# A change to a kernel

A Trainium2 kernel in raw Bass. Each change is traced through the code before it is run; then its result is given, and at the end why.

## The inputs

From the reference program:

~~~python
kernel_name = 'mk_decoder_preln_d1_seqx_r8_6795c0'
~~~

The reference program's inputs, by name, type and shape:

~~~text
x: float32 [128, 64, 128]
ctx_1024: float32 [128, 64, 128]
mask_BxS2_if1: int32 [128, 64]
L0_attn_Wq: float32 [128, 128]
L0_attn_Wk: float32 [128, 128]
L0_attn_Wv: float32 [128, 128]
L0_attn_Wo: float32 [128, 128]
L0_ffn_ln_scale: float32 [128]
L0_ffn_ln_bias: float32 [128]
L0_ffn_gate_w: float32 [8, 128]
L0_ffn_Wg: float32 [8, 128, 256]
L0_ffn_Wu: float32 [8, 128, 256]
L0_ffn_Wd: float32 [8, 256, 128]
L0_ffn_sWg: float32 [128, 256]
L0_ffn_sWu: float32 [128, 256]
L0_ffn_sWd: float32 [256, 128]
~~~

## The kernel

This version passes the check below. Parts that the changes do not touch are left out, as marked.

~~~python
import numpy as np
import concourse.bass as bass
from concourse import mybir
from contextlib import ExitStack
F32 = mybir.dt.float32
BF16 = mybir.dt.bfloat16
F32R = mybir.dt.float32r
I32 = mybir.dt.int32
ALU = mybir.AluOpType
ACT = mybir.ActivationFunctionType
AX = mybir.AxisListType.X
P = 128
SEQS, T, D = 128, 64, 128
TOKENS = SEQS * T
H, DH = 16, 8
HALF = DH // 2
TILES = TOKENS // P
GT = 4
GROUPS = TILES // GT
GS = GT * P // T
GN = GT * P
R, C = 8, 2
NP = GS // 2
RH = R // 2
PN = 2 * R * T
TQ = T // 2
QUARTERS = [(s, q) for s in range(2) for q in (0, TQ)]
E9 = DH + 1
BEHIND = 4
RING = 4
E, INTER, TOP = 8, 256, 2
CH = INTER // P
LN_EPS, DEN_EPS, TOP_EPS = 1e-5, 1e-6, 1e-5
SCALE = DH ** -0.5
MASKED = -1e9 / SCALE
NEVER = -3e38
# ... lines 37 to 43 stand in the diff
SEGS = NPART * E
PART_TILES = [(TOP * GN * n + E * (P - 1)) // P for n in PART_END]
TILE_MAX = PART_TILES[-1]
REGION = TOKENS + P
# ... lines 48 to 54 stand in the diff
def batch_of(g):
# ... lines 56 to 61 stand in the diff
    return first_sent(s - 1)
def early_steps():
    steps = []
    for n, ready in enumerate(PART_TILES[:-1]):
        for _ in range(PARTS[n]):
            steps.append(max(ready + UNROLL - 1, steps[-1] + SUM_EVERY if steps else 0))
    return steps
SUM_AT = early_steps()
LOAD_STEPS = max(TILE_MAX, SUM_AT[-1] + 1)
ROW = D + 2
NOWHERE = 1 << 20
LAG = 6
PAD_BEHIND = 12
E_RING = 6
TILE_BITS = 7
C_STEPS = 18
X_FIRST = 4 * GT
ROW_SLOTS = 4
B_LOADS = 4
SET_ZERO, SET_DVE = 9, 7
Y_RING = 4
SB_ALIGN = 32
CONST = {"ident": P, "late": T, "cos": HALF, "turn": C * HALF, "row": RH, "half": C, "order": E, "before": P,
         "region": E, "place": GT * TOP, "upto": E * E, "share": C, "tile": HALVES, "tile_at": HALVES, "expert_step": SEGS}
CONST_AT = dict(zip(CONST, np.cumsum([0, *CONST.values()])[:-1].tolist()))
CONST_N = sum(CONST.values())
def shape_constants():
    c = np.zeros((P, CONST_N), np.float32)
    def part(name):
        return c[:, CONST_AT[name]:CONST_AT[name] + CONST[name]]
    p = np.arange(P)
    part("ident")[:] = np.eye(P)
    part("late")[:] = np.where((p % T)[:, None] < np.arange(T)[None, :], NEVER, 0.0)
    inv = np.float32(10000.0) ** (-np.arange(HALF, dtype=np.float32) / np.float32(HALF))
    ang = (p % T).astype(np.float32)[:, None] * inv[None, :].astype(np.float32)
    part("cos")[:] = np.cos(ang)
    part("turn")[:] = np.concatenate([-np.sin(ang), np.sin(ang)], axis=1)
    part("row")[:] = (p // DH % RH)[:, None] == np.arange(RH)[None, :]
    part("half")[:] = (p // T)[:, None] == np.arange(C)[None, :]
    part("order")[:] = np.arange(E, 0, -1)[None, :]
    part("before")[:] = p[:, None] < p[None, :]
    part("region")[:] = np.arange(E)[None, :] * REGION
    n = np.arange(GT * TOP)
    part("place")[:] = p[:, None] * GT * TOP + n[None, :]
    part("share")[:] = np.where((p % C)[:, None] == np.arange(C)[None, :], MASKED, 0.0)
    part("upto")[:] = np.tril(np.ones((E, E))).reshape(1, -1)
    numbers = p[:, None] + P * np.arange(HALVES)[None, :]
    part("tile")[:] = numbers
    part("tile_at")[:] = P * numbers
    part("expert_step")[:] = np.diff([*(n % E for n in range(SEGS)), E - 1])[None, :]
# ... lines 112 to 114 left out
def since(g, first):
    return not isinstance(g, int) or g >= first
def decoder_block(nc, x, ctx, mask, wq, wk, wv, wo, ln_scale, ln_bias, gate_w, wg, wu, wd, swg, swu, swd,
                  consts, out):
    routed = nc.dram_tensor("routed", [ROWS, ROW], F32, kind="Internal").ap()
    mixed = nc.dram_tensor("mixed", [TOP * TOKENS, D], F32, kind="Internal").ap()
    with ExitStack() as stack:
        def sb(name, shape, dt=F32):
            room_of[name] = -(-nc.sbuf_base // SB_ALIGN) * SB_ALIGN
            return stack.enter_context(nc.sbuf_tensor(name, shape, dt))
        def in_room_of(other, name, shape, dt, after=0):
# ... lines 126 to 129 left out
        banks = [pair[:, n * 512:(n + 1) * 512] for pair in (pair_x, pair_y) for n in range(2)]\
            + [stack.enter_context(nc.psum_tensor(f"bank{n}", [P, 512], F32)) for n in range(4, 8)]
# ... lines 132 to 134 left out
        X = sb("X", [P, TILES, D])
# ... lines 136 to 144 left out
        before = sb("before", [P, P], BF16)
        ones = sb("ones", [P, P], BF16)
# ... lines 147 to 154 left out
        ident, late, cos, turn, row, halves, order = (
            const(n) for n in ("ident", "late", "cos", "turn", "row", "half", "order"))
# ... lines 157 to 164 left out
        a_xnT = sb("a_xnT", [P, GN])
# ... lines 166 to 168 left out
        qT = sb("qT", [P, 2, GN])
        KQ = sb("KQ", [P, E * 2 * INTER])
        Kt, Qt = (KQ[:, n * 2 * GN:(n + 1) * 2 * GN].rearrange("p (m n) -> p m n", m=2) for n in range(2))
# ... lines 172 to 176 left out
        a_yT = sb("a_yT", [P, GN])
# ... lines 178 to 185 left out
        maskB = sb("maskB", [P, GN], I32)
        ctxT = sb("ctxT", [P, 2, GN])
# ... lines 188 to 196 left out
        c_row = sb("c_row", [P, ROW_SLOTS, GT, TOP, ROW])
# ... lines 198 to 200 left out
        c_min = sb("c_min", [P, TOP, BT])
        c_pick = sb("c_pick", [P, TOP, BT, E])
        c_sel = sb("c_sel", [P, BT, E], BF16)
        c_m = sb("c_m", [P, BT])
        c_best = sb("c_best", [P, TOP + 1, BT])
        c_hit = sb("c_hit", [P, TOP + 1, BT, E])
        c_e = c_hit[:, TOP]
        c_idx = sb("c_idx", [P, ROW_SLOTS, GT, TOP], I32)
        c_place = sb("c_place", [P, GT, TOP])
        c_base = sb("c_base", [P, SEGS])
# ... lines 211 to 213 left out
        def for_lists(name, shape, dt=F32):
            at = sum(list_room.values())
# ... lines 216 to 236 left out
        s_h = Vblk[:, :, :, :, :, :].rearrange("p m b r c e -> p (m b r c e)")[:, 0:2 * CH * GN]\
# ... lines 238 to 241 left out
        f_x = in_room_of("ExT", "f_x", [P, UNROLL, ROW], F32)
        f_xT_hi = in_room_of("phi", "f_xT_hi", [P, 3, P], F32R)
        f_xT_lo = in_room_of("qT", "f_xT_lo", [P, 3, P], F32R)
        s_x_hi = in_room_of("qk", "s_x_hi", [P, 2, GN], F32R)
        s_x_lo = in_room_of("rot", "s_x_lo", [P, 2, GN], F32R)
        shared_up_hi = in_room_of("a_xn", "shared_up_hi", [P, 2, INTER], F32R)
        shared_up_lo = in_room_of("a_xnT", "shared_up_lo", [P, 2, INTER], F32R)
        f_sg, f_h, f_hT = (room[:, n * 3 * INTER:(n + 1) * 3 * INTER].rearrange("p (m i) -> p m i", i=INTER)
                           for room, n in ((qk[:, :], 0), (rot[:, :], 0), (Am[:].rearrange("p m i s r n -> p (m i s r n)"), 0)))
        f_y = in_room_of("Ex", "f_y", [P, UNROLL, D], F32)
        y_rooms = (Cblk[:].rearrange("p m b i c r q e -> p (m b i c r q e)"), Kblk[:].rearrange("p m s r n -> p (m s r n)"))
        y_in = [y_rooms[u // 2][:, u % 2 * TOP * GN:(u % 2 + 1) * TOP * GN] for u in range(Y_RING)]
        names = """w_in g_in x_in0 x_in1 x_in2 con_in s_in m_in ffw_in set_z set_ps set_cp set_gT set_g set_ps2 set_d
            a_st a_ag ac_pw ac_rsd a_xnd a_xnT_ps a_xnTd a_qk_ps a_qkd a_v_ps a_vd a_r2 a_r1 a_mn a_ex a_ph
            a_qT_ps a_kT_ps a_qb a_s a_am a_av a_rc a_yd a_yT_ps a_yTd a_o a_x1
            b_st b_ag b_mn bc_pw b_rsd b_xnd b_qT_ps b_qcd b_in b_cT_ps b_cTd b_bi b_kb b_cb b_s b_mx b_sb
            b_e b_eT_ps b_eTd b_av b_rc b_qt b_yd
            c_st c_ag c_xf c_cp c_var c_xfT_ps c_xfTd c_lg_ps c_lgd c_ch c_ex c_seld
            c_ps c_posd c_read c_idxd c_put c_next c_tick c_sc0 c_sc1 c_sc2 c_sc3
            t_ch t_all t_T t_done t_spare t_padded
            s_xh s_xl s_up s_si s_hd s_dn s_ac
            f_xT_ps f_xTd f_xTl w_hi w_lo f_up f_si f_hd f_hT_ps f_hTd f_dn f_yd
            y_ad y_sum y_st""".split()
        S = {n: stack.enter_context(nc.semaphore(n)) for n in names}
        c_sc = [S["c_sc0"], S["c_sc1"], S["c_sc2"], S["c_sc3"]]
        f_in = [stack.enter_context(nc.semaphore(f"f_in{u}")) for u in range(UNROLL)]
        f_out = [stack.enter_context(nc.semaphore(f"f_out{u}")) for u in range(UNROLL)]
        y_ld = [stack.enter_context(nc.semaphore(f"y_ld{u}")) for u in range(Y_RING)]
        block = stack.enter_context(nc.Block())
        tok = x.rearrange("(t s) k d -> (s k) t d", s=2)
        tok_out = out.rearrange("(t s) k d -> (s k) t d", s=2)
        ctx_v = ctx.rearrange("b k d -> k b d")
        ctx_p = ctx.rearrange("(t s) k d -> (s k) t d", s=2)
        mixed_v = mixed.rearrange("(g p n) d -> g p (n d)", p=P, n=GT * TOP)
        def group(i):
            return bass.ds(i * GT, GT)
        def out_bank(h):
            return FRONT1 if h + 1 < GROUPS else A_O
        def steps(step):
            for s in range(-3, GROUPS):
                step(s, s % 2)
        def pair_before(g, j):
            return (g, j - 1) if j else (g - 1, NP - 1)
        def s_before(s, n):
            return isinstance(s, int) and s < n
        def routed_slots(slot):
            for n in range(TILE_MAX + LAG):
                slot(*divmod(n, UNROLL))
        def tile_of(t, u, back):
            n = t * UNROLL + u - back
            return divmod(n, UNROLL) if 0 <= n < TILE_MAX else None
        def turns_of(u, tiles):
            return len(range(u, tiles, UNROLL))
        @block.sync
        def _(sp):
            sp.dma_start(X[:, 0:GT, :], tok[:, 0:GT, :]).then_inc(S["x_in0"], 16)
            sp.dma_start(con[:, :], consts).then_inc(S["con_in"], 16)
            for n, w in enumerate((wq, wk, wv, wo)):
# ... lines 300 to 303 left out
            sp.dma_start(X[:, GT:X_FIRST, :], tok[:, GT:X_FIRST, :]).then_inc(S["x_in1"], 16)
            def load_ctx(j):
                sp.dma_start(ctxP[:, :, :], ctx_p[:, group(j), :]).then_inc(S["b_in"], 16)
                for half in range(2):
                    sp.dma_start(ctxD[half * T:(half + 1) * T, :, :],
                                 ctx_v[:, bass.ds(j * GS, GS), :]).then_inc(S["b_in"], 16)
                sp.dma_start(maskB[:, :], mask[bass.ds(j * GS, GS), :].rearrange("b k -> (b k)")
                             .rearrange("(o n) -> o n", o=1).to_broadcast([P, GN])).then_inc(S["b_in"], 16)
            for half in range(2):
                sp.dma_start(mask_rows[half * T:(half + 1) * T, :, :], mask.rearrange("(n p) k -> p n k", p=T))\
                    .then_inc(S["m_in"], 16)
            load_ctx(0)
            sp.dma_start(X[:, X_FIRST:TILES, :], tok[:, X_FIRST:TILES, :]).then_inc(S["x_in2"], 16)
            for n, w in enumerate((swg, swu)):
# ... lines 318 to 321 left out
            sp.dma_start(routed[SPARE_AT:ROWS, :].rearrange("(n p) f -> p n f", p=P),
                         pad[:, :].rearrange("p (o f) -> p o f", o=1).to_broadcast([P, SPARE, ROW]))\
# ... lines 324 to 332 left out
            for n, w in enumerate((wg, wu)):
# ... lines 334 to 337 left out
            def pad_lists():
                for e in range(E):
                    at = sp.value_load(t_pad[0:1, e:e + 1], min_val=e * REGION, max_val=(e + 1) * REGION - P)
                    sp.dma_start(routed[bass.ds(at, P), :], pad[:, :]).then_inc(S["t_padded"], 16)
            def load_tile(n):
                t, u = divmod(n, UNROLL)
# ... lines 344 to 346 left out
                sp.dma_start(f_x[:, u, :], routed[bass.ds(at, P), :]).then_inc(f_in[u], 16)
            def load_mixed(i):
                u = i % Y_RING
                if i >= Y_RING:
                    sp.wait_ge(S["y_sum"], i - Y_RING + 1)
                sp.dma_start(y_in[u], mixed_v[i]).then_inc(y_ld[u], 16)
            def store(i):
                sp.wait_ge(S["y_sum"], i + 1)
                sp.dma_start(tok_out[:, group(i), :], X[:, group(i), :]).then_inc(S["y_st"], 16)
# ... lines 356 to 359 left out
            sp.wait_ge(S["t_padded"], 16 * E)
            sp.wait_ge(S["t_spare"], 16)
            for m in range(ROW_SLOTS):
                sp.wait_ge(c_sc[m], 16 * GT * TOP * len(range(m, GROUPS, ROW_SLOTS)))
            for n in range(UNROLL):
                load_tile(n)
            for n in range(UNROLL, LOAD_STEPS):
                if n < TILE_MAX:
                    load_tile(n)
                if n in SUM_AT:
                    i = SUM_AT.index(n)
                    if i + 1 in (1, *(end + 1 for end in PART_END)):
                        for u in range(UNROLL):
                            sp.wait_ge(f_out[u], 16 * turns_of(u, PART_TILES[sum(end <= i for end in PART_END)]))
                    load_mixed(i)
                    if i >= 3:
                        store(i - 3)
            for i in range(EARLY - 3, EARLY):
# ... lines 378 to 386 stand in the diff
                for _ in range(n):
                    pe.matmul(banks[3][:, :].rearrange("p (o n) -> p o n", n=P), ones[:, :],
                              ones[:, :].rearrange("p (o n) -> p o n", o=1).to_broadcast([P, 512 // P, P]),
                              start=True, stop=True)
            pe.wait_ge(S["set_z"], 3)
            idle_products(12)
            pe.wait_ge(S["con_in"], 16)
            pe.wait_ge(S["w_in"], 4 * 16)
            for n in range(4):
                ins = pe.transpose(banks[0][:, n * D:(n + 1) * D], a_xn[:, n, :], ident)
            ins.then_inc(S["set_ps"], 1)
            idle_products(11)
            pe.wait_ge(S["set_cp"], 2)
            def gate_T():
                pe.wait_ge(S["g_in"], 3 * 16)
                pe.transpose(banks[1][:, 0:E], b_xn[0:E, 0, :], ident[0:E, 0:E]).then_inc(S["set_gT"], 1)
            def gate_bias():
                pe.wait_ge(S["set_z"], 1)
# ... lines 405 to 417 left out
            def a_project(f, h):
# ... lines 419 to 423 left out
                for m, bank in enumerate((FRONT1, FRONT0)):
                    for t in range(2):
                        n = 2 * m + t
                        ins = pe.matmul(banks[bank][:, t * 2 * D:(t + 1) * 2 * D], a_xnT[:, n * P:(n + 1) * P],
# ... lines 428 to 438 left out
            def turned_T(bank, a):
                v = rot[:, :].rearrange("p (t a d) -> p t a d", t=GT, a=2)
                w = phi[:, :].rearrange("p (t a d) -> p t a d", t=GT, a=2)
                for t in range(GT):
                    out_t = banks[bank][:, t * P:(t + 1) * P]
# ... lines 444 to 456 left out
            def a_k_T(f, h, d):
                pe.wait_ge(S["a_r1"], f + 1)
                pe.wait_ge(S["a_r2"], 2 * f + 2)
                if on(d) and batch_of(d):
                    pe.wait_ge(S["c_read"], 2 * batch_number(d) + 2)
# ... lines 462 to 464 left out
            def a_mask_first(a, j):
# ... lines 466 to 474 left out
                for i in range(2):
                    half = slice(i * T, (i + 1) * T)
                    pe.matmul(banks[i][:, :].rearrange("p (r n) -> p r n", n=T), never[half].rearrange("p c n -> p (c n)"),
                              query[half, :].rearrange("p (o n) -> p o n", o=1).to_broadcast([T, 2 * RH, T]),
# ... lines 479 to 486 left out
            def b_mask_of(b, j):
                n, row = divmod(GS * b + 2 * j, T)
                for i in range(2):
                    half = slice(i * T, (i + 1) * T)
                    pe.matmul(banks[2 + i][:, :].rearrange("p (s r n) -> p s r n", s=2, r=RH),
                              couple[half, row // 2:row // 2 + 1].to_broadcast([T, P]),
                              bias[half, n, :, :].rearrange("p s (r n) -> p s r n", r=1).to_broadcast([T, 2, RH, T]),
                              start=True, stop=False)
            def quarter_scores(first_bank, stationary, moving, j, s, q, half, par):
                rows = slice(q * DH * RH, (q + 1) * DH * RH)
                return pe.matmul(banks[first_bank + q // C][half * T:(half + 1) * T, s * RH * T:(s + 1) * RH * T],
                                 stationary[rows, par, (2 * j + s) * T:(2 * j + s + 1) * T], moving[rows, j, s, :, :],
# ... lines 499 to 602 left out
                if on(h):
                    pe.wait_ge(S["a_x1"], h + 1)
                else:
                    pe.wait_ge(S["b_qcd"], GROUPS)
                    pe.wait_ge(S["c_xfTd"], c)
                for t in range(GT):
                    ins = pe.transpose(banks[FRONT1][:, t * P:(t + 1) * P], c_row[:, c % ROW_SLOTS, t, 0, 0:D], ident)
                ins.then_inc(S["c_xfT_ps"], 1)
            def c_logits(c, f, d):
                if on(f):
                    pe.wait_ge(S["a_ph"], 2 * f + 2)
                else:
                    pe.wait_ge(S["c_lgd"], c)
                    pe.wait_ge(S["c_read"], 2 * batch_number(c))
                pe.wait_ge(S["c_xfTd"], c + 1)
                for t in range(GT):
                    ins = pe.matmul(banks[FRONT0][:, t * E:(t + 1) * E], xfT[:, c * GN + t * P:c * GN + (t + 1) * P], gateT[:, :],
                                    start=True, stop=True)
# ... lines 621 to 626 stand in the diff
                bank = banks[FRONT0]
# ... lines 628 to 635 stand in the diff
                pe.wait_ge(S["t_all"], 1)
                for kind in range(2):
                    for half in range(HALVES):
                        at = (kind * HALVES + half) * P
                        ins = pe.transpose(banks[FRONT1][0:1, at:at + P], t_all[:, kind, half:half + 1], ident)
                ins.then_inc(S["t_T"], 1)
            def s_up(i, c):
                if i == 0 and c == 0:
                    pe.wait_ge(S["s_in"], 3 * 16)
                    pe.wait_ge(S["w_lo"], 1)
                    pe.wait_ge(S["a_yd"], 2 * GROUPS)
                    pe.wait_ge(S["b_sb"], NP * GROUPS)
                elif i == 0:
                    pe.wait_ge(S["b_eTd"], NP * GROUPS)
                pe.wait_ge(S["s_xl"], i + 1)
                if i:
                    pe.wait_ge(S["s_hd"], CH * (i - 1) + c + 1)
                for m in range(2):
                    for n, (w_part, x_part) in enumerate(((shared_up_hi, s_x_hi), (shared_up_hi, s_x_lo),
# ... lines 655 to 671 left out
            def step(s, par):
# ... lines 673 to 707 left out
                if on(d) and batch_of(d):
# ... lines 709 to 792 left out
            def tile_T(t, u):
                n = t * UNROLL + u
# ... lines 795 to 807 left out
            def load_expert(t, u):
                pe.reg_load(experts[(t * UNROLL + u) % E_RING], tile_entry(1, t * UNROLL + u))
            def expert_of(tile):
                return pe.snap(experts[(tile[0] * UNROLL + tile[1]) % E_RING], min_val=0, max_val=E - 1)
            def tile_up(t, u, e):
                n = t * UNROLL + u
# ... lines 814 to 816 left out
                for k, (x_part, w_part) in enumerate(((f_xT_hi, wup_hi), (f_xT_lo, wup_hi), (f_xT_hi, wup_lo))):
                    ins = pe.matmul(banks[F_UP[n % 2]][:, :], x_part[:, u % 3, :],
                                    w_part[:, bass.ds(e, 1), :, :].rearrange("p o m i -> p (o m i)"),
                                    start=(k == 0), stop=(k == 2))
                ins.then_inc(S["f_up"], 1)
            def hidden_T(t, u):
                pe.wait_ge(S["f_hd"], t * UNROLL + u + 1)
                if t * UNROLL + u == 1:
                    pe.wait_ge(S["s_ac"], GROUPS - 1)
                for c in range(CH):
                    ins = pe.transpose(banks[F_HT[(t * UNROLL + u) % 2]][:, c * P:(c + 1) * P],
                                       f_h[:, u % 3, c * P:(c + 1) * P], ident)
                ins.then_inc(S["f_hT_ps"], 1)
            def tile_down(t, u, e):
                n = t * UNROLL + u
# ... lines 832 to 836 left out
                for c in range(CH):
                    ins = pe.matmul(banks[F_O[n % 2]][:, 0:D], f_hT[:, u % 3, c * P:(c + 1) * P],
                                    wdn[:, bass.ds(e, 1), c, :].rearrange("p o d -> p (o d)"),
                                    start=(c == 0), stop=(c == CH - 1))
                ins.then_inc(S["f_dn"], 1)
            def slot(t, u):
                ready, oldest = tile_of(t, u, 2), tile_of(t, u, LAG)
                if tile_of(t, u, 0) and t * UNROLL + u >= FIRST_TILES:
# ... lines 845 to 856 left out
        def _(act):
# ... lines 858 to 867 left out
            def x_tile(i):
                return lambda t: X[:, bass.ds(i * GT + t, 1), :].rearrange("p o d -> p (o d)")
# ... lines 870 to 876 left out
            def a_qk_evac(f):
                if since(f, 1):
                    act.wait_ge(S["a_ph"], 2 * f)
                for m, bank in enumerate((FRONT1, FRONT0)):
                    act.wait_ge(S["a_qk_ps"], 2 * f + m + 1)
                    act.copy(qk[:, m * GN:(m + 1) * GN], banks[bank][:, :]).then_inc(S["a_qkd"], 1)
            def a_v_evac(f, par):
# ... lines 884 to 888 left out
                for c in range(C):
                    rows = slice(c * T, (c + 1) * T)
                    act.copy(Vblk[rows, par, :, :, c, 0:DH],
                             banks[FRONT1][rows, :].rearrange("p (b r e) -> p b r e", r=R, e=DH))\
                        .then_inc(S["a_vd"], 1)
            def a_exp(f):
                for m, (bank, s_T) in enumerate(((FRONT1, S["a_qT_ps"]), (FRONT0, S["a_kT_ps"]))):
                    act.wait_ge(s_T, f + 1)
                    act.activation(qk[:, m * GN:(m + 1) * GN], banks[bank][:, :], ACT.Relu, scale=-1.0)\
# ... lines 898 to 936 left out
            def c_norm(c, par):
                slot = c % ROW_SLOTS
                if since(c, ROW_SLOTS):
                    act.wait_ge(c_sc[slot], 16 * TOP * GT * (c // ROW_SLOTS))
                rs, nm = (c_rs, c_nm) if c + 1 < GROUPS else (a_rs, a_nm)
                normalise(x_tile(c), rs, nm, lambda t: c_row[:, slot, t, 0, 0:D], S["ac_rsd"], c + 6, S["c_xf"])
            def c_norm_evac(c, par):
                act.wait_ge(S["c_xfT_ps"], c + 1)
                act.copy(xfT[:, c * GN:(c + 1) * GN], banks[FRONT1][:, :]).then_inc(S["c_xfTd"], 1)
# ... lines 946 to 948 left out
            def c_exp(c):
                n = len(batch_of(c)) * GT
                act.wait_ge(S["c_ch"], C_STEPS * batch_number(c) + 3)
                act.activation(c_e[:, 0:n, :], c_q[:, 0:n, :], ACT.Exp, scale=-1.0).then_inc(S["c_ex"], 1)
            def s_high(i):
# ... lines 954 to 958 left out
                act.copy(s_x_hi[:, i % 2, :], xfT[:, i * GN:(i + 1) * GN]).then_inc(S["s_xh"], 1)
# ... lines 960 to 968 left out
            def step(s, par):
# ... lines 970 to 1023 left out
                if on(c) and batch_of(c):
# ... lines 1025 to 1075 left out
                    if i >= 7 and i - 6 < E:
                        w_high(i - 6)
            steps(step)
            drain()
            def tile_T_evac(t, u):
                n = t * UNROLL + u
                act.wait_ge(S["f_xT_ps"], n + 1)
                if since(t, 1) or u >= 3:
                    act.wait_ge(S["f_up"], n - 2)
                act.copy(f_xT_hi[:, u % 3, :], banks[F_X[n % 2]][:, 0:P]).then_inc(S["f_xTd"], 1)
            def tile_silu(t, u):
                act.wait_ge(S["f_up"], t * UNROLL + u + 1)
                act.activation(f_sg[:, u % 3, :], banks[F_UP[(t * UNROLL + u) % 2]][:, 0:INTER], ACT.Silu).then_inc(S["f_si"], 1)
            def tile_end(t, u):
                act.wait_ge(S["f_dn"], t * UNROLL + u + 1)
                act.activation(f_y[:, u, :], banks[F_O[(t * UNROLL + u) % 2]][:, 0:D], ACT.Copy, scale=f_x[:, u, D:D + 1]).then_inc(S["f_yd"], 1)
            def slot(t, u):
                for stage, back in ((tile_T_evac, 0), (tile_silu, 2), (tile_end, LAG)):
                    tile = tile_of(t, u, back)
# ... lines 1095 to 1103 stand in the diff
            pool.memset(pad[:, :], 0.0).then_inc(S["set_z"], 1)
            pool.memset(ones[:, :], 1.0).then_inc(S["set_z"], 1)
            pool.memset(minus_half[:, :], -0.5).then_inc(S["set_z"], 1)
            pool.memset(epsilon[:, :], LN_EPS).then_inc(S["set_z"], 1)
            pool.memset(minus_one[:, :], -1.0).then_inc(S["set_z"], 1)
            pool.memset(Vblk[:, :, :, :, :, :], 0.0).then_inc(S["set_z"], 1)
            pool.memset(Cblk[:], 0.0).then_inc(S["set_z"], 1)
            def carry_wait(u):
                return pool.tensor_tensor(tick[:, u:u + 1], minus_half[:, 0:1], minus_half[:, 0:1], ALU.add)
            rows = row.rearrange("p (s r o) -> p s r o", s=1, o=1).to_broadcast([P, 2, RH, T])
            def a_c_rsqrt(e, c):
                lo, hi = (0 if on(e) else GT), (2 * GT if on(c) else GT)
                n = e + 1
                if on(e):
                    pool.wait_ge(S["a_ag"], GT * e + GT)
                    if e:
                        pool.wait_ge(S["a_xnd"], GT * e)
                if on(c):
                    pool.wait_ge(S["c_ag"], GT * c + GT)
# ... lines 1123 to 1125 left out
                pool.tensor_tensor(rs, ac_mv[:, lo:hi, 1], epsilon[:, lo:hi], ALU.add).then_inc(S["ac_pw"], 1)
# ... lines 1127 to 1131 left out
            def c_last_rsqrt():
                c = GROUPS - 1
                pool.wait_ge(S["a_ag"], GT * GROUPS + GT)
                pool.tensor_tensor(a_rs, a_mv[:, :, 1], epsilon[:, 0:GT], ALU.add).then_inc(S["ac_pw"], 1)
# ... lines 1136 to 1145 left out
                pool.tensor_tensor(b_rs, b_rs, epsilon[:, 0:GT], ALU.add).then_inc(S["c_var"], 1)
                pool.wait_ge(S["c_var"], 3 * c + 3)
                pool.tensor_tensor(b_rs, b_rs, minus_half[:, 0:GT], ALU.pow).then_inc(S["bc_pw"], 1)
            def b_c_rsqrt(h, c):
# ... lines 1150 to 1162 left out
                if on(h):
                    pool.tensor_tensor(b_rs, b_mv[:, :, 1], epsilon[:, 0:GT], ALU.add).then_inc(S["b_mn"], 1)
                if on(c):
                    pool.wait_ge(S["c_var"], 3 * c + 2)
                    pool.tensor_tensor(c_rs2, c_rs2, epsilon[:, 0:GT], ALU.add).then_inc(S["c_var"], 1)
# ... lines 1168 to 1174 left out
            def build(dst, src, j):
                both = src[:, 2 * j * T:2 * (j + 1) * T].rearrange("p (s r n) -> p s r n", s=2, r=1)
                return pool.tensor_tensor(dst[:, j, :, :, :], both.to_broadcast([P, 2, RH, T]), rows, ALU.mult)
# ... lines 1178 to 1189 left out
            def a_rope(f):
# ... lines 1191 to 1195 left out
                for half in range(2):
                    pool.tensor_tensor(dst[:, :, half, :], src[:, :, 1 - half, :],
                                       turn[:, half * HALF:(half + 1) * HALF].rearrange("p (o f) -> p o f", o=1)
                                       .to_broadcast([P, GT * 2 * H, HALF]),
                                       ALU.mult).then_inc(S["a_r2"], 1)
            def c_destination(d, par):
# ... lines 1202 to 1209 left out
                pool.tensor_scalar(c_place[:, :, :], c_place[:, :, :], float(TOP * GN), None, ALU.add).then_inc(S["c_next"], 1)
            def c_scatter(d, par, k):
# ... lines 1212 to 1219 left out
                t, n = divmod(k, TOP)
                pool.indirect_dma_start(routed[:, :], bass.IndirectOffsetOnAxis(ap=c_idx[:, d % ROW_SLOTS, t, n:n + 1], axis=0),
# ... lines 1222 to 1240 left out
            def step(s, par):
                e, f, a, h, b, c, d = s + 2, s + 1, s, s - 1, s - 2, s - 3, s - BEHIND
                odd = 1 - par
                sent, first = rest_sent(s), first_sent(s)
# ... lines 1245 to 1283 left out
                if first is not None:
                    values_of_a(a, 2)
                    c_scatter(first, par, 0)
                if on(f):
                    a_block(f, 1, odd)
            def drain():
                last, before_last, none = GROUPS - 1, GROUPS - 2, GROUPS
                odd, even = last % 2, before_last % 2
                def send(d, first, end):
                    for k in range(first, end):
# ... lines 1294 to 1330 left out
                for n in range(GT):
                    send(before_last, TOP * n, TOP * n + TOP)
                    if n < GT - 1:
                        split_weights(3 + n)
                for n in range(GT):
                    send(last, TOP * n, TOP * n + TOP)
# ... lines 1337 to 1341 left out
            for m in range(2):
                for c in range(C):
                    mark = halves[:, c:c + 1].rearrange("p (a o) -> p a o", o=1)
                    pool.tensor_copy(Vblk[:, m, :, :, c, DH], mark.to_broadcast([P, GS, R]))
                    for q in range(2):
                        mark = halves[:, q:q + 1].rearrange("p (a o) -> p a o", o=1)
                        ins = pool.tensor_copy(Cblk[:, m, :, :, c, :, q, DH],
                                               mark.rearrange("p (b i) r -> p b i r", i=1).to_broadcast([P, GS, 2, RH // 2]))
# ... lines 1350 to 1357 left out
            def tile_scatter(t, u):
                pool.wait_ge(S["f_yd"], t * UNROLL + u + 1)
                pool.indirect_dma_start(mixed[:, :],
                                        bass.IndirectOffsetOnAxis(ap=f_x[:, u, D + 1:D + 2].bitcast(I32), axis=0),
                                        f_y[:, u, :], None, bounds_check=TOP * TOKENS - 1, oob_is_err=False)\
                    .then_inc(f_out[u], 16)
            def slot(t, u):
                tile = tile_of(t, u, LAG)
# ... lines 1366 to 1369 left out
        def _(dve):
# ... lines 1371 to 1378 left out
            def x_tile(i):
                return lambda t: X[:, bass.ds(i * GT + t, 1), :].rearrange("p o d -> p (o d)")
# ... lines 1381 to 1383 left out
            def a_rotate(f):
                dve.wait_ge(S["a_qkd"], 2 * f + 2)
                n = GT * 2 * H * 2
                dve.tensor_tensor(rot[:, :].rearrange("p (n f) -> p n f", f=HALF),
                                  qk[:, :].rearrange("p (n f) -> p n f", f=HALF),
                                  cos.rearrange("p (o f) -> p o f", o=1).to_broadcast([P, n, HALF]), ALU.mult)\
# ... lines 1390 to 1397 left out
            def a_feature(f, par):
# ... lines 1399 to 1402 left out
                for m, (bank, dst) in enumerate(((FRONT1, qT[:, par, :]), (FRONT0, Kt[:, par, :]))):
                    dve.scalar_tensor_tensor(dst, banks[bank][:, :], 0.0, qk[:, m * GN:(m + 1) * GN], ALU.max, ALU.add)\
                        .then_inc(S["a_ph"], 1)
            def a_divide(g, m):
# ... lines 1407 to 1412 left out
                dve.scalar_tensor_tensor(a_y[:, 2 * m:2 * m + 2, :].rearrange("p t (n e) -> p t n e", e=DH),
                                         a_rec[:, :, :].rearrange("p t (n o) -> p t n o", o=1).to_broadcast([P, 2, H, DH]),
                                         1.0 / DEN_EPS, num[:, :, :, 0:DH], ALU.min, ALU.mult).then_inc(S["a_yd"], 1)
            def a_residual(h):
                dve.wait_ge(S["a_o"], h + 1)
                xs = X[:, group(h), :]
                dve.tensor_tensor(xs, xs, banks[out_bank(h)][:, :].rearrange("p (t d) -> p t d", t=GT), ALU.add)\
# ... lines 1420 to 1430 left out
            def b_shift(b, j):
# ... lines 1432 to 1437 left out
                dve.tensor_tensor(Ex[:, j % 2].rearrange("p i s r n -> p (i s r) n"), scores,
                                  mx[:, j % 2, :].rearrange("p (r o) -> p r o", o=1).to_broadcast([P, 2 * R, T]),
                                  ALU.subtract).then_inc(S["b_sb"], 1)
            def b_divide(g, m):
# ... lines 1442 to 1446 left out
                dve.tensor_tensor(quotient, quotient,
                                  b_rec[:, :, :].rearrange("p t (n o) -> p t n o", o=1).to_broadcast([P, 2, H, DH]),
                                  ALU.mult).then_inc(S["b_qt"], 1)
                dve.wait_ge(S["b_qt"], 2 * g + m + 1)
                xs = X[:, bass.ds(g * GT + 2 * m, 2), :].rearrange("p t (n e) -> p t n e", e=DH)
                dve.tensor_tensor(xs, xs, quotient, ALU.add).then_inc(S["b_yd"], 1)
# ... lines 1453 to 1459 left out
            def per_token(v, n):
                return v[:, 0:n].rearrange("p (t o) -> p t o", o=1).to_broadcast([P, n, E])
            def per_expert(v, n):
                return v.rearrange("p (o e) -> p o e", o=1).to_broadcast([P, n, E])
            def c_chain(c):
# ... lines 1465 to 1467 left out
                return len(batch_of(c)) * GT, chain
            def c_softmax(c):
# ... lines 1470 to 1475 left out
                if batch_of(c):
# ... lines 1477 to 1482 left out
            def c_first(d):
# ... lines 1484 to 1488 left out
                chain(dve.scalar_tensor_tensor(c_t[:, 0:n, :], pick, TAKEN, q, ALU.mult, ALU.add), 7)
            def c_second(d):
# ... lines 1491 to 1497 left out
                dve.tensor_tensor(c_sel[:, 0:n, :], c_pick[:, 0, 0:n, :], pick, ALU.add).then_inc(S["c_seld"], 1)
            def slots_of(d):
                slot, n = batch_of(d)[0] % ROW_SLOTS, len(batch_of(d))
                return slice(slot, slot + n)
            def c_weights(d):
                n, chain = c_chain(d)
                dve.wait_ge(S["c_ex"], batch_number(d) + 1)
                dve.wait_ge(S["c_idxd"], batch_number(d) + 1)
                chain(dve.tensor_tensor(c_hit[:, 0:TOP, 0:n, :], c_pick[:, :, 0:n, :],
                                        c_e[:, 0:n, :].rearrange("p (o t) e -> p o t e", o=1).to_broadcast([P, TOP, n, E]),
                                        ALU.mult), 13)
                chain(dve.tensor_reduce(c_best[:, :, 0:n], c_hit[:, :, 0:n, :], AX, ALU.add), 14)
                m = c_m[:, 0:n]
                chain(dve.scalar_tensor_tensor(m, c_best[:, TOP, 0:n], TOP_EPS, c_best[:, 0, 0:n], ALU.mult, ALU.add), 15)
                chain(dve.tensor_tensor(m, m, c_best[:, 1, 0:n], ALU.add), 16)
                chain(dve.reciprocal(m, m), 17)
                chain(dve.tensor_tensor(c_row[:, slots_of(d), :, :, D].rearrange("p s t n -> p n (s t)"), c_best[:, 0:TOP, 0:n],
                                        m.rearrange("p (o t) -> p o t", o=1).to_broadcast([P, TOP, n]), ALU.mult),
                      C_STEPS)
            def c_index(d):
                n, b = len(batch_of(d)) * GT, batch_number(d)
# ... lines 1519 to 1535 stand in the diff
            def link(ins):
                links[0] += 1
                ins.then_inc(S["t_ch"], 1)
# ... lines 1539 to 1545 stand in the diff
                                       c_base[:, :].rearrange("p (n e) -> p n e", e=E), region, ALU.subtract))
                link(dve.tensor_scalar(t_int[:, :], t_cnt[:, :], float(P - 1), None, ALU.add))
                link(dve.tensor_scalar(t_int[:, :], t_int[:, :], TILE_BITS, None, ALU.arith_shift_right))
                link(dve.memset(t_cum[:, 0, :], 0.0))
                link(dve.tensor_copy(t_cum[:, 1:NPART + 1, :].rearrange("p n e -> p (n e)"), t_int[:, :]))
                link(dve.tensor_tensor(t_nt[:, :, :], t_cum[:, 1:NPART + 1, :], t_cum[:, 0:NPART, :], ALU.subtract))
            def tiles_per_expert():
                upto = const("upto").rearrange("p (o a b) -> p o a b", o=1, b=E)
                link(dve.tensor_tensor(t_sq[:, :, :, :], upto.to_broadcast(by_list),
                                       t_nt[:, :, :].rearrange("p n (o e) -> p n o e", o=1).to_broadcast(by_list),
                                       ALU.mult))
                link(dve.tensor_reduce(t_end[:, :, :], t_sq[:, :, :, :], AX, ALU.add))
                link(dve.tensor_reduce(t_before[:, :], t_cum[:, 0:NPART, :], AX, ALU.add))
                link(dve.tensor_tensor(t_end[:, :, :], t_end[:, :, :],
                                       t_before[:, :].rearrange("p (n o) -> p n o", o=1).to_broadcast([P, NPART, E]), ALU.add))
            def tiles():
                ends = t_end[:, :, :].rearrange("p n e -> p (n e)")
                region = const("region").rearrange("p (n e) -> p n e", n=1).to_broadcast([P, NPART, E])
                at = t_at[:, 0:SEGS].rearrange("p (n e) -> p n e", e=E)
                link(dve.tensor_tensor(at, t_cum[:, 1:NPART + 1, :], t_end[:, :, :], ALU.subtract))
                link(dve.scalar_tensor_tensor(at, at, float(P), region, ALU.mult, ALU.add))
                link(dve.tensor_scalar(t_at[:, SEGS:SEGS + 1], ends[:, SEGS - 1:SEGS], float(-P), float(SPARE_AT), ALU.mult, ALU.add))
                link(dve.tensor_tensor(t_step[:, :], t_at[:, 1:SEGS + 1], t_at[:, 0:SEGS], ALU.subtract))
            def tile_rows():
                ends = t_end[:, :, :].rearrange("p n e -> p (n e)")
                by_half = [P, HALVES, SEGS]
                def per_half(v):
                    return v.rearrange("p (o s) -> p o s", o=1).to_broadcast(by_half)
                number = const("tile").rearrange("p (h o) -> p h o", o=1).to_broadcast(by_half)
# ... lines 1575 to 1577 left out
                link(dve.tensor_reduce(t_all[:, 0, :], t_sel[:, :, :], AX, ALU.add))
                link(dve.tensor_tensor(t_all[:, 0, :], t_all[:, 0, :], const("tile_at"), ALU.add))
                dve.tensor_reduce(t_all[:, 1, :], t_ge[:, :, :], AX, ALU.add).then_inc(S["t_all"], 1)
# ... lines 1581 to 1583 left out
            def s_low(i):
# ... lines 1585 to 1587 left out
                dve.tensor_tensor(s_x_lo[:, i % 2, :], xfT[:, i * GN:(i + 1) * GN], s_x_hi[:, i % 2, :], ALU.subtract)\
# ... lines 1589 to 1593 left out
            def s_add(i):
                dve.wait_ge(S["s_dn"], i + 1)
                xs = X[:, group(i), :]
                dve.tensor_tensor(xs, xs, banks[S_O[i % 2]][:, :].rearrange("p (t d) -> p t d", t=GT), ALU.add)\
                    .then_inc(S["s_ac"], 1)
            def step(s, par):
                e, f, a, h, b, c, d = s + 2, s + 1, s, s - 1, s - 2, s - 3, s - BEHIND
                odd = 1 - par
                if on(d) and batch_of(d):
# ... lines 1603 to 1609 left out
                if on(d) and batch_of(d):
# ... lines 1611 to 1624 left out
                if on(d) and batch_of(d):
# ... lines 1626 to 1628 left out
                if on(d) and batch_of(d):
# ... lines 1630 to 1642 left out
            def drain():
# ... lines 1644 to 1667 left out
                for i in range(GROUPS):
# ... lines 1669 to 1698 left out
                    if i == 10:
                        tiles()
# ... lines 1701 to 1710 left out
            dve.tensor_copy(before[:, :], const("before")).then_inc(S["set_d"], 1)
            dve.tensor_copy(never[:, :, :], late.rearrange("p (o n) -> p o n", o=1).to_broadcast([P, C, T]))\
                .then_inc(S["set_d"], 1)
            dve.tensor_tensor(query[:, :], ident[:, 0:T], ident[:, T:2 * T], ALU.add).then_inc(S["set_d"], 1)
            dve.wait_ge(S["set_d"], 4)
            one_of_two = query[:, :].rearrange("p (m c) -> p c m", c=C)
            dve.tensor_tensor(couple[:, :], one_of_two[:, 0], one_of_two[:, 1], ALU.add).then_inc(S["set_d"], 1)
            dve.tensor_copy(c_base[:, 0:E], const("region")).then_inc(S["set_d"], 1)
# ... lines 1719 to 1721 left out
            def tile_low(t, u):
                n = t * UNROLL + u
                dve.wait_ge(S["f_xTd"], n + 1)
                if since(t, 1) or u >= 3:
                    dve.wait_ge(S["f_up"], n - 2)
                dve.tensor_tensor(f_xT_lo[:, u % 3, :], banks[F_X[n % 2]][:, 0:P], f_xT_hi[:, u % 3, :], ALU.subtract)\
                    .then_inc(S["f_xTl"], 1)
            def hidden(t, u):
                dve.wait_ge(S["f_si"], t * UNROLL + u + 1)
                dve.tensor_tensor(f_h[:, u % 3, :], f_sg[:, u % 3, :], banks[F_UP[(t * UNROLL + u) % 2]][:, INTER:2 * INTER],
                                  ALU.mult).then_inc(S["f_hd"], 1)
            def hidden_evac(t, u):
                dve.wait_ge(S["f_hT_ps"], t * UNROLL + u + 1)
                dve.tensor_copy(f_hT[:, u % 3, :], banks[F_HT[(t * UNROLL + u) % 2]][:, 0:INTER]).then_inc(S["f_hTd"], 1)
            def mixed_sum(i, o):
                u = i % Y_RING
                xs = X[:, group(i), :]
                mine = y_in[u].rearrange("p (t o d) -> p o t d", t=GT, o=TOP)[:, o]
                if o == 0:
                    dve.wait_ge(y_ld[u], 16 * (i // Y_RING + 1))
                    dve.tensor_tensor(xs, xs, mine, ALU.add).then_inc(S["y_ad"], 1)
# ... lines 1743 to 1748 stand in the diff
                    if tile:
                        stage(*tile)
# ... lines 1751 to 1762 stand in the diff
def kernel(**inputs):
    import numpy as _np
    import concourse.bacc as _bacc
    from concourse import mybir as _mybir
    from concourse.bass_utils import run_bass_kernel_spmd as _run
    nc = _bacc.Bacc("TRN2", target_bir_lowering=False, num_devices=1)
    arrays, args = {}, []
    for name in _INS:
        a = _np.ascontiguousarray(inputs[name])
        arrays[f"in_{name}"] = a
        args.append(nc.dram_tensor(f"in_{name}", a.shape, _mybir.dt.from_np(a.dtype), kind="ExternalInput").ap())
    a = shape_constants()
    arrays["shape_constants"] = a
    args.append(nc.dram_tensor("shape_constants", a.shape, _mybir.dt.from_np(a.dtype), kind="ExternalInput").ap())
    args.append(nc.dram_tensor("block_out", (SEQS, T, D), _mybir.dt.float32, kind="ExternalOutput").ap())
    decoder_block(nc, *args)
    r = _run(nc, [arrays], core_ids=[0])
    return r.results[0]["block_out"]
~~~

## The check

Each version is built for the chip and then run in the instruction-level simulator with its race detector on. The run must end, and the outputs must be finite and agree with the reference within bounds. A version can fail by a data race, a semaphore race, a deadlock, NaN or inf, wrong values, a read of memory that it has not written, or a refusal by the build. The simulator fills memory that was never written with NaN and refuses most reads of bytes that still belong to an earlier tile. The race detector takes semaphore waits and drains, with what follows from them, as order. Queue order serves between TensorE's matmuls and transposes, except in the row-tile case below; on another engine it does not order a compute instruction's write after an earlier compute instruction's read, whatever the distance. It also counts as data races, when nothing orders them, two engines on one PSUM bank and 32-partition quadrant, reads included; two matmuls from different row tiles of one tiling mode into one bank and quadrant; and two Pool instructions in which different Q7 cores both read or both write the same 16 partitions, the cores being counted from each operand's start partition. A wait on an engine's compute instruction covers its earlier compute instructions. Most reads of SBUF or PSUM bytes last written under another tensor's name are refused, padding included.

## Change 1, to the kernel above

~~~diff
--- before.py
+++ after.py
@@ -37,7 +37,7 @@
 TAKEN = 3e38
 UNROLL = 15
 FIRST_TILES = 2
-PARTS = (8, 4, 2, 2)
+PARTS = (8, 4, 2, 1, 1)
 NPART = len(PARTS)
 PART_END = [sum(PARTS[:n + 1]) for n in range(NPART)]
 EARLY = PART_END[-2]
@@ -48,7 +48,8 @@
 SPARE = TILE_MAX - TOP * TOKENS // P
 SPARE_AT = E * REGION
 ROWS = SPARE_AT + SPARE * P
-SUM_EVERY = 3
+SUM_EVERY = 4
+SUM_BEHIND = 3
 HALVES = -(-TILE_MAX // P)
 BT = 2 * GT
 BATCHES = GROUPS // 2
@@ -56,6 +57,8 @@
     return (g - 1, g) if g % 2 else ()
 def batch_number(g):
     return g // 2
+def part_of(g):
+    return sum(end <= g for end in PART_END)
 def first_sent(s):
     return s - BEHIND - 1 if s > BEHIND else None
 def rest_sent(s):
@@ -378,9 +381,11 @@
                 store(i)
             for u in range(UNROLL):
                 sp.wait_ge(f_out[u], 16 * turns_of(u, TILE_MAX))
-            for i in range(EARLY, GROUPS):
-                load_mixed(i)
-            sp.wait_ge(S["y_st"], 16 * GROUPS)
+            for half in range(2):
+                rows = slice(half * TOP * GN // 2, (half + 1) * TOP * GN // 2)
+                sp.dma_start(y_in[(GROUPS - 1) % Y_RING][:, rows], mixed_v[GROUPS - 1][:, rows])\
+                    .then_inc(y_ld[(GROUPS - 1) % Y_RING], 16)
+            sp.wait_ge(S["y_st"], 16 * (GROUPS + 1))
         @block.tensor
         def _(pe):
             def idle_products(n):
@@ -621,6 +626,7 @@
                 ins.then_inc(S["c_lg_ps"], 1)
             def c_positions(d, h):
                 tiles = len(batch_of(d)) * GT
+                until = GT if part_of(d) > part_of(batch_of(d)[0]) else 0
                 pe.wait_ge(S["c_seld"], batch_number(d) + 1)
                 if on(h):
                     pe.wait_ge(S["a_yTd"], h + 1)
@@ -628,8 +634,9 @@
                 pe.matmul(bank[:, 0:tiles * E], before[:, :], c_sel[:, 0:tiles, :].rearrange("p t e -> p (t e)"),
                           start=True, stop=False, skip_group_check=True)
                 for t in range(tiles):
-                    ins = pe.matmul(bank[:, (t + 1) * E:(tiles + 1) * E], ones[:, :],
-                                    c_sel[:, t:t + 1, :].to_broadcast([P, tiles - t, E]), start=False,
+                    further = 1 if t < until else 0
+                    ins = pe.matmul(bank[:, (t + 1) * E:(tiles + 1 + further) * E], ones[:, :],
+                                    c_sel[:, t:t + 1, :].to_broadcast([P, tiles - t + further, E]), start=False,
                                     stop=(t == tiles - 1), skip_group_check=True)
                 ins.then_inc(S["c_ps"], 1)
             def tile_table_T():
@@ -1095,9 +1102,10 @@
                     if tile:
                         stage(*tile)
             routed_slots(slot)
-            for i in range(EARLY, GROUPS):
-                act.wait_ge(S["y_sum"], i + 1)
-                act.dma_start(tok_out[:, group(i), :], X[:, group(i), :]).then_inc(S["y_st"], 16)
+            for half in range(2):
+                tiles = bass.ds((GROUPS - 1) * GT + half * GT // 2, GT // 2)
+                act.wait_ge(S["y_sum"], GROUPS + half)
+                act.dma_start(tok_out[:, tiles, :], X[:, tiles, :]).then_inc(S["y_st"], 16)
         @block.gpsimd
         def _(pool):
             pool.memset(rot[:, 0:P], 1.0).then_inc(S["set_z"], 1)
@@ -1519,17 +1527,19 @@
                 first = batch_of(d)[0]
                 dve.wait_ge(S["c_ps"], b + 1)
                 bank = banks[FRONT0]
-                part = sum(end <= first for end in PART_END)
+                part, last_part = part_of(first), part_of(d)
                 come_from = part - 1 if first and first in PART_END else part
-                base, held = (c_base[:, n * E:(n + 1) * E] for n in (come_from, part))
+                base, held, held_last = (c_base[:, n * E:(n + 1) * E] for n in (come_from, part, last_part))
                 at = bank[:, 0:n * E].rearrange("p (t e) -> p t e", e=E)
                 dve.tensor_tensor(at, at, per_expert(base, n), ALU.add).then_inc(S["c_posd"], 1)
                 dve.wait_ge(S["c_posd"], b + 1)
-                dve.tensor_tensor(held, base, bank[:, n * E:(n + 1) * E], ALU.add).then_inc(S["c_read"], 1)
+                if last_part > part:
+                    dve.tensor_tensor(held, base, bank[:, (n + 1) * E:(n + 2) * E], ALU.add).then_inc(S["c_read"], 1)
+                dve.tensor_tensor(held_last, base, bank[:, n * E:(n + 1) * E], ALU.add).then_inc(S["c_read"], 1)
                 dve.tensor_tensor(c_hit[:, 0:TOP, 0:n, :], c_pick[:, :, 0:n, :],
                                   at.rearrange("p (o t) e -> p o t e", o=1).to_broadcast([P, TOP, n, E]),
                                   ALU.mult).then_inc(S["c_read"], 1)
-                dve.wait_ge(S["c_read"], 2 * b + 2)
+                dve.wait_ge(S["c_read"], 2 * b + 2 + last_part - part)
                 dve.tensor_reduce(c_idx[:, slots_of(d), :, :].rearrange("p s t n -> p n (s t)"), c_hit[:, 0:TOP, 0:n, :], AX, ALU.max)\
                     .then_inc(S["c_idxd"], 1)
             links = [0]
@@ -1539,7 +1549,7 @@
                 dve.wait_ge(S["t_ch"], links[0])
             by_list = [P, NPART, E, E]
             def counts():
-                dve.wait_ge(S["c_read"], 2 * BATCHES)
+                dve.wait_ge(S["c_read"], 2 * BATCHES + 1)
                 link(dve.tensor_copy(t_pad[:, :], c_base[0:1, SEGS - E:SEGS]))
                 region = const("region").rearrange("p (n e) -> p n e", n=1).to_broadcast([P, NPART, E])
                 link(dve.tensor_tensor(t_cnt[:, :].rearrange("p (n e) -> p n e", e=E),
@@ -1743,6 +1753,16 @@
                 else:
                     dve.wait_ge(S["y_ad"], i + 1)
                     dve.tensor_tensor(xs, xs, mine, ALU.add).then_inc(S["y_sum"], 1)
+            def mixed_half(half):
+                i = GROUPS - 1
+                u = i % Y_RING
+                tiles = slice(half * GT // 2, (half + 1) * GT // 2)
+                xs = X[:, bass.ds(i * GT + half * GT // 2, GT // 2), :]
+                mine = y_in[u].rearrange("p (t o d) -> p o t d", t=GT, o=TOP)
+                dve.wait_ge(y_ld[u], 16 * (i // Y_RING + 1 + half))
+                dve.tensor_tensor(xs, xs, mine[:, 0, tiles, :], ALU.add).then_inc(S["y_ad"], 1)
+                dve.wait_ge(S["y_ad"], GROUPS + half)
+                dve.tensor_tensor(xs, xs, mine[:, 1, tiles, :], ALU.add).then_inc(S["y_sum"], 1)
             def slot(t, u):
                 for stage, back in ((tile_low, 0), (hidden_evac, 5), (hidden, 2)):
                     tile = tile_of(t, u, back)
@@ -1751,12 +1771,16 @@
                 if t * UNROLL + u == FIRST_TILES - 1:
                     s_add(GROUPS - 1)
                 for o in range(TOP):
-                    if t * UNROLL + u + 1 - o in SUM_AT:
-                        mixed_sum(SUM_AT.index(t * UNROLL + u + 1 - o), o)
+                    loaded = t * UNROLL + u + 1 - o - SUM_BEHIND
+                    if loaded in SUM_AT:
+                        mixed_sum(SUM_AT.index(loaded), o)
             routed_slots(slot)
-            for i in range(EARLY, GROUPS):
-                for o in range(TOP):
-                    mixed_sum(i, o)
+            for i, loaded in enumerate(SUM_AT):
+                if loaded + SUM_BEHIND > TILE_MAX + LAG:
+                    for o in range(TOP):
+                        mixed_sum(i, o)
+            for half in range(2):
+                mixed_half(half)
 _INS = ["x", "ctx_1024", "mask_BxS2_if1", "L0_attn_Wq", "L0_attn_Wk", "L0_attn_Wv", "L0_attn_Wo", "L0_ffn_ln_scale",
         "L0_ffn_ln_bias", "L0_ffn_gate_w", "L0_ffn_Wg", "L0_ffn_Wu", "L0_ffn_Wd", "L0_ffn_sWg", "L0_ffn_sWu",
         "L0_ffn_sWd"]
~~~

### Trace

1. The diff, in order.
- `PARTS` becomes (8, 4, 2, 1, 1): NPART, PART_END, EARLY, SEGS, PART_TILES, SUM_AT and the list tables change.
- `SUM_EVERY` becomes 4; `SUM_BEHIND = 3` and `part_of` are new.
- Sync tail: group 15 is loaded as two half DMAs into `y_in[3]`, both incrementing `y_ld[3]`; the final `y_st` wait becomes 16 * 17.
- `c_positions`: an extra 8-column block in FRONT0 when a batch spans two parts.
- Scalar tail: two half stores, waiting for `y_sum`.
- `c_index`: a second base write, and one more `c_read` increment.
- `counts`: waits for `c_read` 17.
- Vector: `mixed_half`, a shifted `mixed_sum`, and a new tail.

2. Constants. GROUPS = 16, GN = 512, E = 8. PART_END = 8, 12, 14, 15, 16; EARLY = 15; SEGS = 40. PART_TILES = (1024n + 1016) // 128 = 71, 103, 119, 127, 135. TILE_MAX = 135, SPARE = 7, HALVES = 2. `expert_step` is the diff of 41 numbers, which gives 40 = SEGS. `t_pad` reads `c_base[0:1, 32:40]`, the fifth part. The list-room lines are left out, so that total cannot be formed; the growth includes 8 columns in several tables and 64 in `t_sq`.

3. SUM_AT: 85, 89, ..., 113 (eight), 117, 121, 125, 129, 133, 137, 141. That is 15 entries, so LOAD_STEPS = 142. Could the sync loop and Vector wait on each other? At step 85 sync waits for `f_out` of tiles below 71, and Vector needs group 0 only at slots 87 and 88. Tile 70 ends at slot 76. At i = 14 the part index is 3, so sync waits for 127 tiles, which is right for group 14. `store(i - 3)` needs a sum at least 12 slots old, before its tiles run short. No cycle appears.

4. Is every early sum done exactly once? Slots run 0 to 140. Load 137 is added at slots 139 (o = 0) and 140 (o = 1). Load 141 would need slots 143 and 144, which do not exist. The tail tests `loaded + SUM_BEHIND > TILE_MAX + LAG`: 144 > 141 takes it, 140 > 141 does not. Load 138 would fall between the two, but it is absent from SUM_AT. Groups 0 to 14 are each summed once, so `y_sum` = `y_ad` = 15 before the halves.

5. Batches and parts. Only d = 15 gives `part_of(14) = 3`, `part_of(15) = 4`; batches 6/7, 8/9, 10/11 and 12/13 stay in one part. For it `tiles` = 8 and `until` = 4. At t = 0 the output is columns 8:80, nine blocks, and the operand has 8 - 0 + 1 = 9. At t = 3 the output is 32:80, six blocks, and the operand has six. At t = 4 it is 40:72, four blocks. Block 9 thus receives t = 0..3, the total of group 14; block 8 receives all eight. The first matmul has `start=True`, whose clear covers the whole bank by the Trainium skill's PSUM page, so block 9 is overwritten at t = 0 and then added to. The counts are right.

6. Bases for that batch: first = 14 is in PART_END, so `come_from` = 2. `held` (part 3) = base + block 9, and `held_last` (part 4) = base + block 8; these are disjoint slices of `c_base`. The increments for b = 7 take `c_read` from 14 to 17, and `2 * b + 2 + last_part - part` is 17. `counts` waits for 2 * 8 + 1 = 17. `c_logits` for c = 15 waits for 14, unaffected. Any other `c_read` waits in the drain are not printed and are left there.

7. Stores. Sync stores 0 to 11 in the loop and 12, 13, 14 after it: 15 increments. Scalar adds two, 17 in all, and the wait is 16 * 17. Scalar waits for `y_sum` 16 and 17; `mixed_half` raises it to 16 after half 0 and to 17 after half 1. The tiles are 60:62 and 62:64. The `y_ad` waits are 16 and 17, against one increment per half on top of 15. These agree.

8. Reuse of `y_in[3]`. Its former owner is group 11; sync passed `y_sum` >= 12 in `store(11)`, and later stores waited for more. The row halves are columns 0:512 and 512:1024, and with "p (t o d)" they hold t = 0, 1 and t = 2, 3. `mine[:, 0, tiles, :]` is [P, 2, D] like `xs`. Both operands are ordinary SBUF access patterns on Vector.

9. The semaphore of those halves. Groups 3, 7 and 11 leave `y_ld[3]` at 48. Sync then issues, with nothing between,
`sp.dma_start(y_in[(GROUPS - 1) % Y_RING][:, rows], mixed_v[GROUPS - 1][:, rows])` twice, each with `.then_inc(y_ld[...], 16)`. Vector waits for `16 * (i // Y_RING + 1 + half)`: 64 for half 0, 80 for half 1. Can 64 be reached without half 0? Both DMAs are in flight at once, and nothing makes the second's 16 wait for the first's. Half 1's increments, or a mixture, can bring 48 to 64 while half 0's bytes are still landing.

10. Does queue order close it? Both are issued from sync, on one queue. The Trainium skill's DMA page states that completion is not FIFO per issuing engine, and warns that when two DMAs in flight share a semaphore a wait for the earlier count can pass before the earlier data has landed; it asks for one semaphore per in-flight slot. The check here takes semaphore waits and drains, with what follows from them, as order, and no wait stands between these two loads. So nothing orders the increments.

11. Comparison with shared semaphores in the printed code: `w_in` is awaited at 4 * 16, `t_padded` at 16 * E and `y_st` at its total, each meeting all increments. `load_mixed` separates successive uses of one `y_ld` by the `y_sum` wait. The wait for 64 is a partial count of two concurrent DMAs. The suspicion stands.

12. Weighing. Counts, bases, PSUM blocks, tail sums and stores agree. The wait for 64 on `y_ld[3]` can be met by either half's increments, on every schedule issued. The consequence would be Vector reading unlanded columns, a data race behind the same cause, but the ambiguous wait itself comes first. The forecast is a semaphore race.

Verdict before the run: it fails with a semaphore race (chance of passing: 8 in 100).

### Result

The version failed with a semaphore race.

~~~text
SemaphoreRace: DVE (I-23760) waits for semaphore $252 y_ld3 >= 64, which can be met by SP (I-2395) (incremented it to 64) and also by SP (I-2396) (incremented it to 80): on hardware the wait may pass after either.
~~~

## Trying a fix

Step 9 found it: I-2395 and I-2396 are sync's two half loads, taking `y_ld3` to 64 and 80 while Vector waits for 64. Each half needs its own semaphore; `y_ld[0]`, at 64 after group 12, serves half 1 without a new allocation.

~~~diff
--- before.py
+++ after.py
@@ -385,5 +385,5 @@
                 rows = slice(half * TOP * GN // 2, (half + 1) * TOP * GN // 2)
                 sp.dma_start(y_in[(GROUPS - 1) % Y_RING][:, rows], mixed_v[GROUPS - 1][:, rows])\
-                    .then_inc(y_ld[(GROUPS - 1) % Y_RING], 16)
+                    .then_inc(y_ld[(GROUPS - 1 + half) % Y_RING], 16)
             sp.wait_ge(S["y_st"], 16 * (GROUPS + 1))
         @block.tensor
@@ -1760,5 +1760,5 @@
                 xs = X[:, bass.ds(i * GT + half * GT // 2, GT // 2), :]
                 mine = y_in[u].rearrange("p (t o d) -> p o t d", t=GT, o=TOP)
-                dve.wait_ge(y_ld[u], 16 * (i // Y_RING + 1 + half))
+                dve.wait_ge(y_ld[(i + half) % Y_RING], 16 * ((i + half) // Y_RING + 1))
                 dve.tensor_tensor(xs, xs, mine[:, 0, tiles, :], ALU.add).then_inc(S["y_ad"], 1)
                 dve.wait_ge(S["y_ad"], GROUPS + half)
~~~

Half 0 alone takes `y_ld[3]` from 48 to 64. Half 1 alone takes `y_ld[0]` from 64 to 80; `store(12)` waits for `y_sum` 13, so that increment follows Vector's wait for group 12. The buffer stays `y_in[3]`. The remaining risk is a second fault behind the first, likely a left-out drain wait on `c_read` that still counts 16 although the last batch now ends at 17. The printed counts agree, so passing is more likely. Chance of passing: 77 in 100.

The patched version passed the check.

The run confirms separate counts for the halves; the patched version was not run on a chip. The patch cures the fault and keeps both loads in flight, giving nothing up. "Each half needs its own semaphore" is too strong: with `y_ld[3]` shared, both halves waiting for 80 would also be sound, without the early start on half 0. The forecast's left-out `c_read` wait was a guess, and the check found no fault there.

## Why change 1 failed

The deciding rule comes from the message and from the Trainium skill's DMA page: two DMAs in flight that share a semaphore can satisfy the earlier count before the earlier data has landed.

On a chip the first addition could read columns of `y_in[3]` not yet landed, so wrong sums are possible there too (not run). The earlier code had one load per `y_ld` turn, separated by the `y_sum` wait in `load_mixed`.

The trace in hindsight. Steps 9 and 10 decided it. Recounted: PART_TILES 71, 103, 119, 127, 135; 15 entries in SUM_AT, the last 141; `c_read` 17; 17 store increments; all hold. One figure is false: the sum that step 3's `store(i - 3)` needs ends at slot `loaded + 3`, so it is 9 slots old, not 12 (12 is the age of its load); the conclusion that no cycle appears stands. Step 2's list-room space rested partly on left-out lines; step 6 left any unprinted `c_read` waits of the drain open. The patched version keeps those same lines, so its pass settles the build's space, any such waits and the extra FRONT0 block for the check. The data race that step 12 named behind the same cause is removed by the same repair.

To carry over. When two DMAs can be in flight together, as when one load is split in two, check whether both increment one semaphore and whether a wait uses the partial count; such a count does not show that either DMA has landed whole.
